# A change to a kernel

A Trainium2 kernel in raw Bass. Each change is traced through the code before it is run; then its result is given, and at the end why.

## The inputs

From the reference program:

~~~python
kernel_name = 'mk_flamingo_gated_d1_seqx_r2_279a30'
~~~

The reference program's inputs, by name, type and shape:

~~~text
x: float32 [8, 512, 512]
ctx_1024: float32 [8, 512, 512]
mask_SxS2_bk1: bool [512, 512]
g_xattn: float32 [1]
g_ffn: float32 [1]
L0_xattn_q_w: float32 [512, 512]
L0_xattn_q_b: float32 [512]
L0_xattn_k_w: float32 [512, 512]
L0_xattn_k_b: float32 [512]
L0_xattn_v_w: float32 [512, 512]
L0_xattn_v_b: float32 [512]
L0_xattn_o_w: float32 [512, 512]
L0_xattn_o_b: float32 [512]
L0_ffn_W_r: float32 [512, 512]
L0_ffn_W_k: float32 [512, 512]
L0_ffn_W_v: float32 [512, 512]
L0_ffn_mu_r: float32 [512]
L0_ffn_mu_k: float32 [512]
~~~

## The kernel

This version passes the check below. Parts that the changes do not touch are left out, as marked.

~~~python
from contextlib import ExitStack
import concourse.bass as bass
from concourse import mybir
F32 = mybir.dt.float32
F32R = mybir.dt.float32r
BF16 = mybir.dt.bfloat16
U8 = mybir.dt.uint8
I32 = mybir.dt.int32
ALU = mybir.AluOpType
ACT = mybir.ActivationFunctionType
P = 128
B, S, D = 8, 512, 512
NH, HD = 16, 32
CH = D // P
TT = S // P
GH = P // HD
GROUPS = NH // GH
TILES = GH * TT
EPS = 1e-5
SCALE = 1.0 / float(HD) ** 0.5
MASKED = 2.0 ** 100
RSQRT_MAGIC = float(0x5F3759DF)
NEWTON = 3
TERMS = 3
END = TILES + 1
def parts(kind, n, *steps):
    return {step: [(kind, n, part, len(steps))] for part, step in enumerate(steps)}
PE_SIDE = [
# ... lines 29 to 33 left out
def out_side(pe_side, lag):
    table = [{} for _ in range(GROUPS)]
    for c in range(GROUPS):
        for step, items in pe_side[c].items():
            for kind, n, part, of in items:
                if part == of - 1:
                    at = step + 1 + (lag if kind != "V" else 0)
                    table[c].setdefault(at if at < TILES else END, []).append((kind, n))
    return table
def prepare_at(nb):
    first, then = nb - 2, nb - 1
    if nb == 1:
        return {(0, 1, 15): ("xT", 2), (0, 2, 0): ("xT", 3)}
    return {(first, 3, 0): ("rows", 0), (first, 3, 2): ("rows", 1), (first, 3, 10): ("rows", 2),
            (first, 3, 12): ("rows", 3), (first, 3, 14): ("xT", 0), (then, 0, 3): ("xT", 1), (then, 0, 10): ("store", 0),
            (then, 0, 14): ("spread", 0), (then, 1, 10): ("xT", 2), (then, 1, 12): ("xT", 3)}
def stats_at(nb):
    return (None, None, (0, 0, 5), (0, 0, 9)) if nb == 1 else (
        (nb - 2, 3, 7), (nb - 2, 3, 9), (nb - 1, 0, 3), (nb - 1, 0, 5))
DIVIDE_STEP = 12
C_ITEMS, T_ITEMS = [("C", n) for n in range(CH)], [("T", n) for n in range(TT)]
PROLOGUE = C_ITEMS + T_ITEMS + [("K", 0), ("Q", 0), ("V", 0)]
SECOND = {(0, 0, 1): "K", (0, 0, 3): "Q"}
PE_SIDE_LAST = [PE_SIDE[0], PE_SIDE[1], parts("V", 3, *range(0, 6)), {}]
PE_SIDES = [PE_SIDE, PE_SIDE_LAST]
ORDER, ORDER_LAST = ([item for c in range(GROUPS) for item in
                      [i[:2] for step in range(END) for i in pe_side[c].get(step, []) if i[2] == 0] + [("R", c)]]
                     for pe_side in PE_SIDES)
ORDERS = [PROLOGUE] + [ORDER] * (B - 1) + [ORDER_LAST]
HI_SIDE, LO_SIDE = ([out_side(pe_side, lag) for pe_side in PE_SIDES] for lag in (0, 1))
S_BANKS, SIDE_BANKS = 3, 2
SM_RING, P_RING = 4, 4
AHEAD_S, AHEAD_P = 3, 2
HEAD = 1
DMA_HEAD = 16
BANDS = 3
UNIT = 256
UM = UNIT // P
LAST_SIDE = {
# ... lines 73 to 75 left out
LAST_RESIDUAL, LAST_STATS, LAST_NORM = ((2, 13), (2, END)), (2, END), (3, 3)
LAST_TURNED = ((3, 5), (3, 6))
LAST_DIFFERENCE, LAST_MIXED, LAST_SECOND_RESIDUAL = (3, 9), (3, 11), (3, 14)
LAST_BY_ACT = ((3, 4), (3, 10))
def build(nc, x, ctxT, mask, g_xattn, g_ffn, wq, bq, wk, bk, wv, bv, wo, bo, wr, wkk, wvv, mur, muk, ident_d, xT_d, out,
# ... lines 81 to 84 left out
    def sem(name):
        return keep.enter_context(nc.semaphore(name))
    def sb(stack, name, shape, dt=F32):
        return stack.enter_context(nc.sbuf_tensor(name, shape, dt))
    with keep:
        banks = [keep.enter_context(nc.psum_tensor(f"bank{i}", [P, 512], F32)) for i in range(8)]
# ... lines 91 to 133 left out
        def halves(name, *shape):
            return [sb(stage2, f"{name}{h}", [P, *shape]) for h in range(2)]
        def pair(name):
            return [sb(stage2, f"{name}_{part}", [P, CH, UNIT], F32R) for part in ("hi", "lo")]
# ... lines 138 to 177 left out
        x_ld, c_ld = [sem(f"x_ld{t}") for t in range(TT)], sem("c_ld")
        rows_ld, xT_ld = [sem("rows_ld0"), sem("rows_ld1")], [sem("xT_ld0"), sem("xT_ld1")]
        mr_copy, mr_st, mr_ld = sem("mr_copy"), sem("mr_st"), sem("mr_ld")
        x_mid, x_hat, x_hi, x_lo = sem("x_mid"), sem("x_hat"), sem("x_hi"), sem("x_lo")
        ct_hi, ct_lo = sem("ct_hi"), sem("ct_lo")
        bn_done, mv_done, root_chain, xhat_done = sem("bn_done"), sem("mv_done"), sem("root_chain"), sem("xhat_done")
        side_mm, side_hi, side_done = sem("side_mm"), sem("side_hi"), sem("side_done")
        part_st = [[sem(f"{n}_{part}_st") for part in ("hi", "lo")] for n in "qk"]
        stacked = [sem(f"{n}_stacked") for n in "qk"]
        copied = [[sem(f"{n}_copied_head{j}") for j in range(GH)] for n in "qk"]
        rows1_ld, rings_set, root_first = sem("rows1_ld"), sem("rings_set"), sem("root_first")
        second_mm, second_hi, second_lo = ([sem(f"{n}_second_{what}") for n in "qk"] for what in ("mm", "hi", "lo"))
        pv_mm = sem("pv_mm")
        s_mm, s_min, p_exp, p_tr = sem("s_mm"), sem("s_min"), sem("p_exp"), sem("p_tr")
        pt_out = [sem("pt_out_even"), sem("pt_out_odd")]
        rden_ready, rden_st, rden_ld, ctx_done = sem("rden_ready"), sem("rden_st"), sem("rden_ld"), sem("ctx_done")
        ctx_st = [sem("ctx_st0"), sem("ctx_st1")]
        w2_ld, w2r_ld = [sem("w2_ld0"), sem("w2_ld1")], sem("w2r_ld")
        o_last = [sem("o_last0"), sem("o_last1")]
        w2_hi_done, w2_lo_done = ([sem(f"w2_{what}_done{n}") for n in range(4)] for what in ("hi", "lo"))
        c2_ld, x2_ld = [sem("c2_ld0"), sem("c2_ld1")], [sem("x2_ld0"), sem("x2_ld1")]
        c2_hi, c2_lo, xb_done = sem("c2_hi"), sem("c2_lo"), sem("xb_done")
        o_mm, x1_done, bn2_done, mv2_done = sem("o_mm"), sem("x1_done"), sem("bn2_done"), sem("mv2_done")
        root_chain2, xh_done, t_mm, xT_done, carry_done = (
            sem("root_chain2"), sem("xh_done"), sem("t_mm"), sem("xT_done"), sem("carry_done"))
        diff_done, mix_done, mixhi_done, mixlo_done = sem("diff_done"), [sem("mixk"), sem("mixr")], [
            sem("mixk_hi"), sem("mixr_hi")], [sem("mixk_lo"), sem("mixr_lo")]
        k_mm, r_mm, v_mm = sem("k_mm"), sem("r_mm"), sem("v_mm")
        relu_done, kact_done, kacthi_done, kactlo_done, recept_done = (
            sem("relu_done"), sem("kact_done"), sem("kacthi_done"), sem("kactlo_done"), sem("recept_done"))
        y_done, o_done = sem("y_done"), sem("o_done")
        out_st = [sem("out_st0"), sem("out_st1")]
        def number(b, item, kinds):
            at = 0 if b is None else b + 1
            before = sum(len([i for i in order if i[0] in kinds]) for order in ORDERS[:at])
            return before + [i for i in ORDERS[at] if i[0] in kinds].index(item)
        def side_no(b, item):
            return number(b, item, "CTKQVR")
        def side_bank_of(b, item):
            if (b, item) == (None, ("V", 0)):
                return first_v_bank
            if item in T_ITEMS:
                return turn_bank[item[1]]
            if (b, item) == (B - 1, ("R", GROUPS - 1)):
                return r_bank[0]
            return side_bank[side_no(b, item) % SIDE_BANKS]
        o_bank = [side_bank_of(B - 1, item) for item in (("V", GROUPS - 1), ("R", GROUPS - 2))]
        def mm_no(b, item):
            return number(b, item, "TKQVR")
        def hi_no(b, item):
            return number(b, item, "CTKQ")
        def done(number):
            return number + 1 + SIDE_BANKS
        def listed(table, b, c, step):
            return table[is_last(b)][c].get(step, [])
        def is_last(b):
            return b == B - 1
        def column_parts(b, h, m):
            if is_last(b) and h == 1 and m == UM - 1:
                return slice(0, UNIT), slice(UNIT, D)
            return (slice(0, D),)
        def by_dve(b, c, i):
            return i % 2 == 0 and not (is_last(b) and (c, i) in LAST_BY_ACT)
        def tile_no(b, c, i):
            return b * (GROUPS * TILES) + (c * TILES + i)
        def where(c, i):
            c, i = c + i // TILES, i % TILES
            return c % 2, i // TT, i % TT
        def blocks(bank):
            return bank[:].rearrange("p (a t) -> p a t", a=TT)
        CHAIN, CHAIN_FIRST = 3 + 4 * NEWTON, 3 + 3 * NEWTON
        block = keep.enter_context(nc.Block())
        @block.sync
        def _(sp):
            def load_x(t):
                sp.dma_start(x_rows[:, t, :], x[bass.ds(t * P, P), :]).then_inc(x_ld[t], 16)
            def load_ctx(b):
                if b == 1:
                    sp.wait_ge(bn_done, 2 * TT)
                if b > 1:
                    sp.wait_ge(ct_lo, (b - 1) * CH)
                sp.dma_start(cT_raw[:], ctxT[bass.ds(b * D, D), :].rearrange("(a p) t -> p a t", p=P)).then_inc(c_ld, 16)
            def load_w(n, w):
                sp.dma_start(pT[:, n, :, :], w.rearrange("(a p) e -> p a e", p=P)).then_inc(w_ld[n], 16)
            for t in range(TT):
                load_x(t)
            sp.dma_start(ident[:], ident_d).then_inc(ident_ld, 16)
            load_w(1, wk)
            load_ctx(0)
            for t, a in ((bq_col, bq), (bk_col, bk)):
                sp.dma_start(t[:], a).then_inc(bias_ld, 16)
            load_w(0, wq)
            load_w(2, wv)
            sp.dma_start(mask_u8, mask.rearrange("(t p) k -> p t k", p=P)).then_inc(mask_ld, 16)
            sp.dma_start(bv_row[:], bv.to_broadcast([P, D])).then_inc(bv_ld, 16)
            for t, a in ((mur_col, mur), (muk_col, muk)):
                sp.dma_start(t[:], a).then_inc(small_ld, 16)
            sp.dma_start(gates[:, 0:1], g_xattn.to_broadcast([P, 1])).then_inc(small_ld, 16)
            sp.dma_start(gates[:, 1:2], g_ffn.to_broadcast([P, 1])).then_inc(small_ld, 16)
            sp.dma_start(tgbo[:], bo.to_broadcast([P, D])).then_inc(small_ld, 16)
            def copy_rows(which, j, bands, source):
                for band in bands:
                    sp.dma_start(stack[0][which][HD * band:HD * (band + 1), j, :].bitcast(F32),
                                 source[which][HD * j:HD * (j + 1), :].bitcast(F32)).then_inc(copied[which][j], 16)
            sp.wait_ge(side_done, done(side_no(None, ("C", CH - 1))))
            sp.dma_start(cT_raw[:], x[bass.ds(S, S), :].rearrange("(p t) c -> p t c", t=TT)).then_inc(rows1_ld, 16)
            sp.wait_ge(side_done, done(side_no(None, ("K", 0))))
            for j in range(GH):
                copy_rows(1, j, (0, 2), qk_hi)
                copy_rows(1, j, (1,), qk_lo)
            sp.wait_ge(side_done, done(side_no(None, ("Q", 0))))
            for j in range(2, GH):
                copy_rows(0, j, (0, 1), qk_hi)
                copy_rows(0, j, (2,), qk_lo)
            def store_second(kind):
                which = "QK".index(kind)
                sp.wait_ge(second_hi[which], 1)
                sp.dma_start(qk_dram[1, which, 0], qk_hi[which][:].bitcast(F32)).then_inc(part_st[which][0], 16)
                sp.wait_ge(second_lo[which], 1)
                sp.dma_start(qk_dram[1, which, 1], qk_lo[which][:].bitcast(F32)).then_inc(part_st[which][1], 16)
            def store(b, kind, n):
                which = "QK".index(kind)
                g = n if b is None else b * GROUPS + n
                sp.wait_ge(side_hi, hi_no(b, (kind, n)) + 1)
                sp.dma_start(qk_dram[g, which, 0], qk_hi[which][:].bitcast(F32)).then_inc(part_st[which][0], 16)
                sp.wait_ge(side_done, done(side_no(b, (kind, n))))
                sp.dma_start(qk_dram[g, which, 1], qk_lo[which][:].bitcast(F32)).then_inc(part_st[which][1], 16)
            def load_bands(g, kind):
                which = "QK".index(kind)
                sp.wait_ge(s_mm, (g - 1) * TILES + HEAD)
                for part in range(2):
                    sp.wait_ge(part_st[which][part], g * 16)
                    for band in range(BANDS):
                        if ((0, 0, 1), (0, 1, 0))[which][band] == part:
                            sp.dma_start(stack[g % 2][which][HD * band:HD * (band + 1), :, :].bitcast(F32),
                                         qk_dram[g, which, part].rearrange("(j d) t -> d j t", j=GH)).then_inc(
                                             stacked[which], 16)
            def load_turned(b, h):
                sp.dma_start(c_raw[h][:], ctx_dram[bass.ds(b * D, D), :].rearrange("(a p) t -> p a t", p=P)[
                    :, :, h * UNIT:(h + 1) * UNIT]).then_inc(c2_ld[h], 16)
            def load_rows(b, h):
                sp.dma_start(x_in[h][:], x[bass.ds(b * S + h * UNIT, UNIT), :].rearrange(
                    "(m p) c -> p m c", p=P)).then_inc(x2_ld[h], 16)
            W2 = (wo, wkk, wr, wvv)
            def load_w2r():
                sp.wait_ge(side_mm, mm_no(B - 1, ("V", 3)) + 1)
                sp.dma_start(w2r_raw[:], wr.rearrange("(a p) e -> p a e", p=P)).then_inc(w2r_ld, 16)
            def load_w2(n):
                if n == 3:
                    sp.wait_ge(w2_lo_done[0], 1)
                sp.dma_start(w2_raw[n % 3][:], W2[n].rearrange("(a p) e -> p a e", p=P)).then_inc(w2_ld[n % 3], 16)
            def load_first_xT(a):
                sp.wait_ge(side_done, done(side_no(None, ("T", TT - 1))))
                sp.dma_start(x_rows[:, 2 + a, :], xT_d[bass.ds(D + a * P, P), :]).then_inc(xT_ld[a], 16)
            def spread_first_rows():
                sp.wait_ge(mr_copy, 1)
                sp.wait_ge(root_chain, CHAIN)
                sp.dma_start(mr_dram[1].rearrange("(k p t) -> p k t", k=2, p=P), mean_rstd[:]).then_inc(mr_st, 16)
                sp.wait_ge(mr_st, 16)
                sp.dma_start(x_rows[:, 0:2, :].rearrange("p k t -> p (k t)"),
                             mr_dram[1:2, :].to_broadcast([P, 2 * S])).then_inc(mr_ld, 16)
            def store_context(b, c):
                sp.wait_ge(ctx_done, b * GROUPS + c + 1)
                sp.dma_start(ctx_dram[bass.ds(b * D + c * P, P), :], ctx_sb[:, c % 2, :]).then_inc(ctx_st[c % 2], 16)
            def store_rden(b, c):
                sp.wait_ge(side_done, done(side_no(b, ("R", c))))
                sp.dma_start(rden_dram[b * GROUPS + c].rearrange("(r q) -> r q", r=TILES),
                             rden_rows[c % 2]).then_inc(rden_st, 16)
            def spread_rden(g):
                sp.wait_ge(rden_st, (g + 1) * 16)
                sp.wait_ge(ctx_done, g)
                for j in range(GH):
                    sp.dma_start(rden_bc[j * HD:(j + 1) * HD, :],
                                 rden_dram[g:g + 1, j * S:(j + 1) * S].to_broadcast([HD, S])).then_inc(rden_ld, 16)
            def batch(b):
                more = not is_last(b)
                for c in range(GROUPS):
                    g = b * GROUPS + c
                    previous = (b, c - 1) if c else (b - 1, GROUPS - 1)
                    if c == 0 and b:
                        store(b - 1, "Q", 5)
                    if c == 1:
                        store(b, "Q", 2)
                    if c == 3 and more:
                        store(b, "K", 4)
                    if g:
                        store_rden(*previous)
                    if c == 0 and b == 0:
                        store_second("K")
                        load_bands(1, "K")
                        store_second("Q")
                        load_bands(1, "Q")
                    elif c < 3:
                        load_bands(g + 1, "K")
                        load_bands(g + 1, "Q")
                    elif more:
                        load_bands(g + 1, "Q")
                        load_bands(g + 1, "K")
                    if g:
                        spread_rden(g - 1)
                    if c == 0:
                        store(b, "K", 2)
                    if c == 1:
                        store(b, "Q", 3)
                    if c == 1 and not more:
                        load_turned(0, 0)
                        load_turned(0, 1)
                        load_w2(3)
                    if c == 2 and not more:
                        load_w2r()
                    if g:
                        store_context(*previous)
                    if c == 0 and more:
                        load_ctx(b + 1)
                    if c == 0 and b == 0:
                        for a in range(2):
                            load_first_xT(a)
                        spread_first_rows()
                    if c == 1:
                        store(b, "K", 3)
                    if c == 2 and more:
                        store(b, "Q", 4)
                    if c == 3 and more:
                        store(b, "K", 5)
                    if c == 0 and not more:
                        sp.wait_ge(x_lo, (B - 1) * CH)
                        sp.wait_ge(ct_lo, (B - 1) * CH)
                        load_w2(0)
                        load_w2(1)
                    if c == 1 and not more:
                        for which in range(2):
                            for part in range(2):
                                sp.wait_ge(part_st[which][part], (B * GROUPS - 1) * 16)
                        load_rows(0, 0)
                        load_rows(0, 1)
            for b in range(B):
                batch(b)
            sp.wait_ge(ctx_st[0], 16 * 2 * B + DMA_HEAD)
            sp.wait_ge(ctx_st[1], 16 * (2 * B - 1) + DMA_HEAD)
            store_rden(B - 1, GROUPS - 1)
            spread_rden(B * GROUPS - 1)
            def load_unit(u):
                b, h = u // 2, u % 2
                sp.wait_ge(c2_lo, u - 1)
                sp.wait_ge(x1_done, (u - 1) * UM)
                if is_last(b):
                    sp.wait_ge(ctx_st[1], 16 * 2 * B + DMA_HEAD)
                load_turned(b, h)
                load_rows(b, h)
            load_unit(2)
            def step2(b, h):
                u = b * 2 + h
                if u + 3 < 2 * B:
                    load_unit(u + 3)
                if b + h == 0:
                    store_context(B - 1, GROUPS - 1)
                if h and is_last(b):
                    for m in range(UM):
                        for part, cols in enumerate(column_parts(b, h, m)):
                            sp.wait_ge(o_last[m], part + 1)
                            sp.dma_start(out[bass.ds(b * S + h * UNIT + m * P, P), cols], o_sb[:, h, m, cols]).then_inc(
                                out_st[h], 16)
                    return
                sp.wait_ge(o_done, b * 2 + h + 1 + HEAD)
                sp.dma_start(out[bass.ds(b * S + h * UNIT, UNIT), :].rearrange("(m p) c -> p m c", p=P),
                             o_sb[:, h]).then_inc(out_st[h], 16)
            for b in range(B):
                step2(b, 0)
                step2(b, 1)
            sp.wait_ge(out_st[0], 16 * B + DMA_HEAD)
            sp.wait_ge(out_st[1], 16 * (B - 1 + UM + 1) + DMA_HEAD)
        @block.tensor
        def _(pe):
            def three_terms(dst, w_hi, w_lo, r_hi, r_lo, lhs, rhs, last=2, late=None):
                terms = [(w_hi, r_lo), (w_lo, r_hi), (w_hi, r_hi)]
                terms.append(terms.pop(last))
                for part, (left, right) in enumerate(terms):
                    if late and part == TERMS - 1:
                        late()
                    for a in range(CH):
                        mm = nc.tensor.matmul(dst, lhs(left, a), rhs(right, a), start=(part == 0 and a == 0),
                                              stop=(part == TERMS - 1 and a == CH - 1))
                return mm
            def share(total, part, of):
                return range(total * part // of, total * (part + 1) // of)
            def side(b, kind, n, part, of):
                item = (kind, n)
                bank = side_bank_of(b, item)
                if kind == "C":
                    return
                if part == 0 and kind != "T":
                    pe.wait_ge(side_done, side_no(b, item) + 1)
                if part == 0 and (b, kind, n) == (0, "V", 1):
                    pe.wait_ge(second_lo[0], 1)
                if (kind, n) == ("Q", 4):
                    pe.wait_ge(x_lo, b * CH + (share(CH * TERMS, part, of)[-1]) // TERMS + 1)
                if (kind, n) == ("K", 4):
                    pe.wait_ge(ct_lo, b * CH + (share(CH * TERMS, part, of)[-1]) // TERMS + 1)
                if kind == "T":
                    pe.wait_ge(xhat_done, n + 1)
                    for a in range(CH):
                        mm = nc.tensor.transpose(bank[:, a * P:(a + 1) * P], x_rows[:, n, a * P:(a + 1) * P], ident[:])
                if kind in "QK":
                    which = "QK".index(kind)
                    cols = slice((n % 4) * P, (n % 4 + 1) * P)
                    w_hi, w_lo, r_hi, r_lo = w1_hi[which], w1_lo[which], act_hi[which], act_lo[which]
                    for at in share(TERMS * CH, part, of):
                        left, right = ((w_hi, r_lo), (w_lo, r_hi), (w_hi, r_hi))[at % TERMS]
                        mm = nc.tensor.matmul(bank[:], left[:, at // TERMS, cols], right[:, at // TERMS, :],
                                              start=(at == 0), stop=(at == TERMS * CH - 1))
                if kind == "V":
                    for at in share(2 * TERMS * CH, part, of):
                        k, term, a = at // (TERMS * CH), at // CH % TERMS, at % CH
                        keys = 2 * (n % 2) + k
                        left, right = ((act_hi[1], w1_lo[2]), (act_lo[1], w1_hi[2]), (act_hi[1], w1_hi[2]))[term]
                        mm = nc.tensor.matmul(bank[:, k * UNIT:(k + 1) * UNIT], left[:, a, keys * P:(keys + 1) * P],
                                              right[:, a, n // 2 * UNIT:(n // 2 + 1) * UNIT],
                                              start=(term == 0 and a == 0), stop=(term == TERMS - 1 and a == CH - 1))
                if kind == "R":
                    if is_last(b) and n == GROUPS - 2:
                        pe.wait_ge(x1_done, 1)
                    pe.wait_ge(rden_ready, b * GROUPS + n + 1 + HEAD)
                    mm = nc.tensor.transpose(bank[0:TILES, 0:P], rden[:], ident[:])
                if part == of - 1:
                    mm.then_inc(side_mm, 1)
            def scores(b, c, i):
                slot, j, q = where(c, i)
                g = b * GROUPS + c + i // TILES
                if g == 0 and i % TT == 0:
                    for heads in copied:
                        pe.wait_ge(heads[j], BANDS * 16)
                if g and i % TILES == 0:
                    for bands in stacked:
                        pe.wait_ge(bands, g * BANDS * 16)
                pe.wait_ge(s_min, tile_no(b, c, i) + 1)
                nc.tensor.matmul(s_bank[tile_no(b, c, i) % S_BANKS][:], stack[slot][0][:, j, q * P:(q + 1) * P],
                                 stack[slot][1][:, j, :], start=True, stop=True).then_inc(s_mm, 1)
            def transpose_probs(b, c, i):
                pe.wait_ge(p_exp, tile_no(b, c, i) + 1 + SM_RING)
                if (b, c, i) == (0, 0, 1):
                    pe.wait_ge(side_done, done(side_no(None, ("V", 0))))
                pe.wait_ge(pt_out[i % 2], b * (GROUPS * TILES // 2) + (c * TILES + i) // 2 + HEAD)
                for a in range(TT):
                    mm = nc.tensor.transpose(pt_bank[i % 2][:, a * P:(a + 1) * P],
                                             probs[:, i % P_RING, a * P:(a + 1) * P], ident[:])
                mm.then_inc(p_tr, 1)
            def context(b, c):
                for s in range(2):
                    pe.wait_ge(pt_out[s], (b * GROUPS + c + 1) * (TILES // 2) + HEAD)
                pe.wait_ge(ctx_done, b * GROUPS + c)
                for a in range(TT):
                    for j in range(GH):
                        head = c * GH + j
                        mm = nc.tensor.matmul(pv_bank[j * HD:(j + 1) * HD, :], v_sb[:, a, head * HD:(head + 1) * HD],
                                              pT[:, j, a, :], start=(a == 0), stop=(a == TT - 1))
                mm.then_inc(pv_mm, 1)
            pe.wait_ge(ident_ld, 16)
            def product(which, n, bank, w, act_part, start=False, stop=False, ready=None):
                for a in range(CH):
                    if ready:
                        ready(a)
                    mm = nc.tensor.matmul(bank[:], w[which][:, a, n * P:(n + 1) * P], act_part[which][:, a, :],
                                          start=start and a == 0, stop=stop and a == CH - 1)
                return mm
            def first_values(keys):
                for act_part, w in ((act_hi, w1_hi), (act_lo, w1_hi), (act_hi, w1_lo)):
                    if w is w1_lo:
                        pe.wait_ge(w_lo_done, 3)
                    for a in range(CH):
                        mm = nc.tensor.matmul(first_v_bank[:, keys * UNIT:(keys + 1) * UNIT],
                                              act_part[1][:, a, keys * P:(keys + 1) * P], w[2][:, a, 0:UNIT],
                                              start=act_part is act_hi and w is w1_hi and a == 0,
                                              stop=w is w1_lo and a == CH - 1)
                return mm
            def chunk_rounded(a):
                pe.wait_ge(side_hi, hi_no(None, ("C", a)) + 1)
            def chunk_split(a):
                pe.wait_ge(side_done, done(side_no(None, ("C", a))))
            for t in range(TT):
                side(None, "T", t, 0, 1)
            k_first, q_first = side_bank_of(None, ("K", 0)), side_bank_of(None, ("Q", 0))
            pe.wait_ge(w_hi_done, 1)
            product(1, 0, k_first, w1_hi, act_hi, start=True, ready=chunk_rounded)
            pe.wait_ge(w_lo_done, 1)
            product(1, 0, k_first, w1_lo, act_hi)
            product(1, 0, k_first, w1_hi, act_lo, stop=True, ready=chunk_split).then_inc(side_mm, 1)
            product(1, 1, second_bank[1], w1_hi, act_hi, start=True)
            product(1, 1, second_bank[1], w1_lo, act_hi)
            product(1, 1, second_bank[1], w1_hi, act_lo, stop=True).then_inc(second_mm[1], 1)
            pe.wait_ge(w_hi_done, 2)
            pe.wait_ge(side_hi, hi_no(None, ("T", TT - 1)) + 1)
            product(0, 0, q_first, w1_hi, act_hi, start=True)
            pe.wait_ge(side_done, done(side_no(None, ("T", TT - 1))))
            product(0, 0, q_first, w1_hi, act_lo)
            pe.wait_ge(side_done, done(side_no(None, ("K", 0))))
            product(0, 1, second_bank[0], w1_hi, act_hi, start=True)
            pe.wait_ge(w_lo_done, 2)
            product(0, 0, q_first, w1_lo, act_hi, stop=True).then_inc(side_mm, 1)
            product(0, 1, second_bank[0], w1_hi, act_lo)
            product(0, 1, second_bank[0], w1_lo, act_hi, stop=True).then_inc(second_mm[0], 1)
            pe.wait_ge(w_hi_done, 3)
            first_values(0)
            for i in range(AHEAD_S):
                scores(0, 0, i)
            first_values(1).then_inc(side_mm, 1)
            scores(0, 0, AHEAD_S)
            def batch(b):
                for c in range(GROUPS):
                    for i in range(TILES):
                        if i and not (is_last(b) and c == GROUPS - 1 and i + AHEAD_S >= TILES):
                            scores(b, c, i + AHEAD_S)
                        for item in listed(PE_SIDES, b, c, i):
                            side(b, *item)
                        if is_last(b):
                            first_unit(c, i)
                        transpose_probs(b, c, i)
                    for item in listed(PE_SIDES, b, c, TILES):
                        side(b, *item)
# ... lines 596 to 601 left out
            def first_unit(c, i):
                for kind, n, part, of in LAST_SIDE.get(c, {}).get(i, []):
                    if kind == "X":
                        first_turned(n)
                    if kind == "O":
                        first_o_proj(n // UM, n % UM, part, of)
            def first_turned(m):
                if m == 0:
                    pe.wait_ge(x1_done, UM)
                if m == 1:
                    pe.wait_ge(side_done, done(side_no(B - 1, ("R", GROUPS - 2))))
                pe.wait_ge(xh_done, m + 1)
                for a in range(CH):
                    mm = nc.tensor.transpose(o_bank[m][:, a * P:(a + 1) * P], xh[:, m, a * P:(a + 1) * P], ident[:])
                mm.then_inc(t_mm, 1)
# ... lines 617 to 635 left out
            def transposes(b, h):
                u = b * 2 + h
                pe.wait_ge(kact_done, u * UM + HEAD)
                for m in range(UM):
                    pe.wait_ge(xh_done, u * UM + m + 1)
                    for a in range(CH):
                        mm = nc.tensor.transpose(k_bank[m][:, a * P:(a + 1) * P], xh[:, m, a * P:(a + 1) * P], ident[:])
                    mm.then_inc(t_mm, 1)
            for b in range(B):
                batch(b)
            def o_proj(b, h):
                u = b * 2 + h
                pe.wait_ge(c2_lo, u + 1)
                pe.wait_ge(x1_done, u * UM)
                for m in range(UM):
                    three_terms(o_bank[m][:], c_hi, c_lo, w2_hi[0], w2_lo[0],
                                lambda w, a: w[:, a, m * P:(m + 1) * P], lambda r, a: r[:, a, :]).then_inc(o_mm, 1)
# ... lines 653 to 665 left out
            def r_proj(b, h):
                u = b * 2 + h
                pe.wait_ge(w2_lo_done[2], 1)
                pe.wait_ge(mixhi_done[1], u + 1)
                pe.wait_ge(recept_done, u * UM + HEAD)
                if u == 0:
                    pe.wait_ge(side_done, done(side_no(B - 1, ("R", GROUPS - 1))))
                for m in range(UM):
                    three_terms(r_bank[m][:], mix_hi[1], mix_lo[1], w2_hi[2], w2_lo[2],
                                lambda w, a: w[:, a, m * P:(m + 1) * P], lambda r, a: r[:, a, :], last=1,
                                late=lambda: pe.wait_ge(mixlo_done[1], u + 1)).then_inc(r_mm, 1)
            def v_proj(b, h):
                u = b * 2 + h
                pe.wait_ge(w2_lo_done[3], 1)
                pe.wait_ge(kacthi_done, u + 1)
                pe.wait_ge(y_done, u * UM + HEAD)
                for m in range(UM):
                    for part, cols in enumerate(column_parts(b, h, m)):
                        three_terms((v_bank[m], o_bank[0])[part][:, cols], kact_hi, kact_lo, w2_hi[3], w2_lo[3],
                                    lambda w, a: w[:, a, m * P:(m + 1) * P], lambda r, a: r[:, a, cols], last=1,
                                    late=lambda: pe.wait_ge(kactlo_done, u + 1 + HEAD)).then_inc(v_mm, 1)
            def step2(b, h):
                k_proj(b, h)
                r_proj(b, h)
                if h == 0:
                    transposes(b, 1)
                elif not is_last(b):
                    transposes(b + 1, 0)
                v_proj(b, h)
                if not is_last(b):
                    o_proj(b + 1, h)
# ... lines 697 to 700 left out
        def _(act):
            def split_w(n):
                act.wait_ge(w_ld[n], 16)
                nc.scalar.mul(w1_hi[n][:], pT[:, n], -SCALE if n == 0 else 1.0).then_inc(w_hi_done, 1)
# ... lines 705 to 725 left out
            def second(kind):
                which = "QK".index(kind)
                act.wait_ge(second_mm[which], 1)
                for heads in copied[which]:
                    act.wait_ge(heads, BANDS * 16)
                nc.scalar.activation(qk_hi[which][:], second_bank[which][:], ACT.Identity,
                                     bias=(bq_neg, bk_col)[which][:, 1:2]).then_inc(second_hi[which], 1)
            def copy_queries(j):
                for band, source in enumerate((qk_hi, qk_hi, qk_lo)):
                    if j == 0 and band == 2:
                        act.wait_ge(side_done, done(side_no(None, ("Q", 0))))
                    act.dma_start(stack[0][0][HD * band:HD * (band + 1), j, :].bitcast(F32),
                                  source[0][HD * j:HD * (j + 1), :].bitcast(F32)).then_inc(copied[0][j], 16)
            def load_rows(b, t):
                act.wait_ge(x_lo, (b - 1) * CH)
                if t >= 2:
                    act.wait_ge(bn_done, b * TT + t - 1)
                act.dma_start(x_rows[:, t % 2, :],
                              x[bass.ds(b * S, S), :].rearrange("(p t) c -> t p c", t=TT)[t]).then_inc(rows_ld[t % 2], 16)
            def load_xT(b, a):
                act.wait_ge(x_lo, (b - 1) * CH + (a - 1 if a >= 2 else 0))
                act.dma_start(x_rows[:, 2 + a % 2, :], xT_d[bass.ds(b * D + a * P, P), :]).then_inc(xT_ld[a % 2], 16)
            def store_mean_rstd(b):
                act.wait_ge(mr_copy, b)
                act.wait_ge(root_chain, b * CHAIN)
                act.dma_start(mr_dram[b].rearrange("(k p t) -> p k t", k=2, p=P), mean_rstd[:]).then_inc(mr_st, 16)
            def spread_mean_rstd(b):
                act.wait_ge(mr_st, b * 16)
                act.dma_start(x_rows[:, 0:2, :].rearrange("p k t -> p (k t)"),
                              mr_dram[b:b + 1, :].to_broadcast([P, 2 * S])).then_inc(mr_ld, 16)
            def prepare(b, c, i):
                for nb in (b + 1, b + 2):
                    if nb < B and (b, c, i) in prepare_at(nb):
                        what, n = prepare_at(nb)[b, c, i]
                        if what == "rows":
                            load_rows(nb, n)
                        if what == "xT":
                            load_xT(nb, n)
                        if what == "store":
                            store_mean_rstd(nb)
                        if what == "spread":
                            spread_mean_rstd(nb)
            def exp(b, c, i):
                if i == TILES and b * GROUPS + c:
                    act.wait_ge(rden_ready, b * GROUPS + c + HEAD)
                act.wait_ge(s_min, tile_no(b, c, i) + 1 + S_BANKS)
                act.wait_ge(p_tr, tile_no(b, c, i) + 1)
                g = (c + i // TILES) % 2
                k = i % TILES
                nc.scalar.activation(probs[:, i % P_RING, :], neg_s[:, i % SM_RING, :], ACT.Exp,
                                     bias=negmax[:, k:k + 1], scale=-1.0,
                                     accum_out=den[:, g, k:k + 1]).then_inc(p_exp, 1)
            def probs_out(b, c, i):
                _, j, q = where(c, i)
                act.wait_ge(p_tr, tile_no(b, c, i) + 1 + P_RING)
                nc.scalar.copy(pT[:, j, :, q * P:(q + 1) * P], blocks(pt_bank[i % 2])).then_inc(pt_out[i % 2], 1)
# ... lines 782 to 798 left out
            def tile_step(b, c, i):
                if not (is_last(b) and c == GROUPS - 1 and i + AHEAD_P >= TILES):
                    exp(b, c, i + AHEAD_P)
                if (b, c, i) in SECOND:
                    second(SECOND[b, c, i])
                for kind, n in listed(HI_SIDE, b, c, i):
                    side(b, kind, n)
                if not by_dve(b, c, i):
                    probs_out(b, c, i)
            def batch(b):
                for c in range(GROUPS):
                    for i in range(TILES):
                        tile_step(b, c, i)
                        prepare(b, c, i)
                        if is_last(b) and (c, i) in LAST_TURNED:
                            first_turned(LAST_TURNED.index((c, i)))
                    for kind, n in listed(HI_SIDE, b, c, END):
                        side(b, kind, n)
            def first_turned(m):
                act.wait_ge(t_mm, m + 1)
                nc.scalar.copy(xT[0][:, :, 1 + m * P:1 + (m + 1) * P], blocks(o_bank[m])).then_inc(xT_done, 1)
            def context_hi(b, h):
                act.wait_ge(c2_ld[h], b * 16 + 16)
                act.wait_ge(o_mm, (b * 2 + h) * UM)
                nc.scalar.copy(c_hi[:], c_raw[h][:]).then_inc(c2_hi, 1)
            for b in range(B):
                batch(b)
            def xT_out(b, h):
                u = b * 2 + h
                if h == 1:
                    act.wait_ge(xT_done, u * UM)
                    nc.scalar.copy(xT[1][:, :, 0:1], xT[0][:, :, UNIT:UNIT + 1]).then_inc(carry_done, 1)
                for m in range(UM):
                    act.wait_ge(t_mm, u * UM + m + 1)
                    nc.scalar.copy(xT[h][:, :, 1 + m * P:1 + (m + 1) * P], blocks(k_bank[m])).then_inc(xT_done, 1)
            def mixed_hi(b, h, n):
                act.wait_ge(mix_done[n], (b * 2 + h + 1) * CH)
                nc.scalar.copy(mix_hi[n][:], mix[n][:]).then_inc(mixhi_done[n], 1)
# ... lines 837 to 864 left out
            def split_w(n):
                dve.wait_ge(w_hi_done, 1 + (1, 0, 2).index(n))
                nc.vector.scalar_tensor_tensor(out=w1_lo[n][:], in0=pT[:, n], scalar=-SCALE if n == 0 else 1.0,
                                               in1=w1_hi[n][:], op0=ALU.mult, op1=ALU.subtract).then_inc(w_lo_done, 1)
            def row_stats(b, t):
                if b == 0:
                    dve.wait_ge(x_ld[t], 16)
                    rows = x_rows[:, t, :]
                elif b == 1:
                    dve.wait_ge(rows1_ld, 16)
                    rows = cT_raw[:, t, :]
                else:
                    dve.wait_ge(rows_ld[t % 2], ((b - 2) * 2 + t // 2 + 1) * 16)
                    rows = x_rows[:, t % 2, :]
                dve.wait_ge(mv_done, b * TT)
                nc.vector.bn_stats(stats[:, t, :], rows).then_inc(bn_done, 1)
            def mean_and_variance(b):
                if b:
                    if b > 1:
                        dve.wait_ge(root_chain, (b - 1) * CHAIN)
                    dve.wait_ge(mr_copy, b - 1)
                for t in range(TT):
                    dve.wait_ge(bn_done, b * TT + t + 1)
                    nc.vector.bn_aggr(mv[:, t, :], stats[:, t, :]).then_inc(mv_done, 1)
# ... lines 889 to 916 left out
            def divide(b, c):
                g = b * GROUPS + c
                dve.wait_ge(rden_ld, (g + 1) * GH * 16)
                dve.wait_ge(pv_mm, g + 1)
                nc.vector.tensor_tensor(ctx_sb[:, c % 2, :], pv_bank[:], rden_bc[:], ALU.mult).then_inc(ctx_done, 1)
            def mask_and_min(b, c, i):
                _, _, q = where(c, i)
                k = i % TILES
                dve.wait_ge(s_mm, tile_no(b, c, i) + 1 + HEAD)
                dve.wait_ge(p_exp, tile_no(b, c, i) + 1)
                nc.vector.tensor_tensor_reduce(neg_s[:, i % SM_RING, :], s_bank[tile_no(b, c, i) % S_BANKS][:], mask_big[:, q, :], 1.0,
                                               3e38, ALU.add, ALU.min, negmax[:, k:k + 1]).then_inc(s_min, 1)
            def probs_out(b, c, i):
                _, j, q = where(c, i)
                dve.wait_ge(p_tr, tile_no(b, c, i) + 1 + P_RING)
                nc.vector.tensor_copy(pT[:, j, :, q * P:(q + 1) * P], blocks(pt_bank[i % 2])).then_inc(pt_out[0], 1)
            def reciprocals(b, c):
                g = b * GROUPS + c
                dve.wait_ge(p_exp, (g + 1) * TILES + SM_RING)
                nc.vector.reciprocal(rden[:], den[:, c % 2, :]).then_inc(rden_ready, 1)
            def second(kind):
                which = "QK".index(kind)
                dve.wait_ge(second_hi[which], 1)
                nc.vector.scalar_tensor_tensor(out=qk_lo[which][:], in0=second_bank[which][:],
                                               scalar=(bq_neg, bk_col)[which][:, 1:2], in1=qk_hi[which][:],
                                               op0=ALU.add, op1=ALU.subtract).then_inc(second_lo[which], 1)
            def inverse_root_first():
                n = [0]
                def link(ins):
                    n[0] += 1
                    ins.then_inc(root_first, 1)
                    dve.wait_ge(root_first, n[0])
# ... lines 949 to 985 left out
            def gate_bias():
                dve.wait_ge(consts, 2)
                nc.vector.tensor_scalar(tgbo[:], tgbo[:], tg[:, 0:1], None, ALU.mult).then_inc(consts, 1)
            def tile_step(b, c, i):
                if not (is_last(b) and c == GROUPS - 1 and i + AHEAD_S >= TILES):
                    mask_and_min(b, c, i + AHEAD_S)
                if (b, c, i) in SECOND:
                    second(SECOND[b, c, i])
                for kind, n in listed(LO_SIDE, b, c, i):
                    side(b, kind, n)
                if by_dve(b, c, i):
                    probs_out(b, c, i)
# ... lines 998 to 1020 left out
            def context_lo(b, h):
                dve.wait_ge(c2_hi, b * 2 + h + 1)
                nc.vector.tensor_tensor(c_lo[:], c_raw[h][:], c_hi[:], ALU.subtract).then_inc(c2_lo, 1)
# ... lines 1024 to 1044 left out
            def residual(b, h, m, bank):
                dve.wait_ge(o_mm, (b * 2 + h) * UM + m + 1)
                nc.vector.scalar_tensor_tensor(out=x1[h][:, m], in0=bank[:], scalar=tg[:, 0:1],
                                               in1=x_in[h][:, m], op0=ALU.mult, op1=ALU.add).then_inc(x1_done, 1)
            def residual_stats(b, h):
                u = b * 2 + h
                dve.wait_ge(mv2_done, u * UM)
                dve.wait_ge(xh_done, u * UM)
                for m in range(UM):
                    dve.wait_ge(x1_done, u * UM + m + 1)
                    nc.vector.bn_stats(stats2[:, m, :], x1[h][:, m]).then_inc(bn2_done, 1)
                for m in range(UM):
                    dve.wait_ge(bn2_done, u * UM + m + 1)
                    nc.vector.bn_aggr(mv2[:, m, :], stats2[:, m, :]).then_inc(mv2_done, 1)
            def residual1(b, h):
                u = b * 2 + h
                dve.wait_ge(xb_done, u + 1)
                dve.wait_ge(o_done, u - 1 + HEAD)
                for m in range(UM):
                    residual(b, h, m, o_bank[m])
                residual_stats(b, h)
            def normalise2(b, h):
                u = b * 2 + h
                dve.wait_ge(root_chain2, (u + 1) * CHAIN)
                dve.wait_ge(t_mm, u * UM)
                for m in range(UM):
                    nc.vector.tensor_scalar(xh[:, m], x1[h][:, m], mv2[:, m, 0:1], rstd2[:, m:m + 1],
                                            ALU.subtract, ALU.mult).then_inc(xh_done, 1)
            def difference(b, h):
                u = b * 2 + h
                dve.wait_ge(xT_done, (u + 1) * UM)
                if h == 1:
                    dve.wait_ge(carry_done, b + 1)
                dve.wait_ge(mix_done[1], u * CH)
                nc.vector.tensor_tensor(diff[:], xT[h][:, :, 1:1 + UNIT], xT[h][:, :, 0:UNIT],
                                        ALU.subtract).then_inc(diff_done, 1)
                dve.wait_ge(diff_done, u + 1)
            def mixed(b, h, n):
                dve.wait_ge(mixlo_done[n], b * 2 + h)
                for a in range(CH):
                    nc.vector.scalar_tensor_tensor(out=mix[n][:, a], in0=diff[:, a],
                                                   scalar=(muk_col, mur_col)[n][:, a:a + 1],
                                                   in1=xT[h][:, a, 0:UNIT], op0=ALU.mult,
                                                   op1=ALU.add).then_inc(mix_done[n], 1)
            def mixed_lo(b, h, n):
                dve.wait_ge(mixhi_done[n], b * 2 + h + 1)
                nc.vector.tensor_tensor(mix_lo[n][:], mix[n][:], mix_hi[n][:], ALU.subtract).then_inc(mixlo_done[n], 1)
# ... lines 1092 to 1150 left out
                def link(ins):
                    n[0] += 1
                    ins.then_inc(sem_, 1)
                    pool.wait_ge(sem_, base + n[0])
# ... lines 1155 to 1162 left out
            def rstd_of(b):
                pool.wait_ge(mv_done, (b + 1) * TT)
                pool.wait_ge(root_first, CHAIN_FIRST)
                pool.wait_ge(mr_st, (b - 1) * 16)
                nc.gpsimd.tensor_copy(mean_rstd[:, 0, :], mv[:, :, 0]).then_inc(mr_copy, 1)
                inverse_root((b - 1) * CHAIN, root_chain, mv[:, :, 1], var_eps[:], mean_rstd[:, 1, :], newton[:])
            def centre(b, a):
                pool.wait_ge(xT_ld[a % 2], ((b - 1) * 2 + a // 2 + 1) * 16)
                pool.wait_ge(mr_ld, b * 16)
                nc.gpsimd.tensor_tensor(x_rows[:, 2 + a % 2, :], x_rows[:, 2 + a % 2, :], x_rows[:, 0, :],
                                        ALU.subtract).then_inc(x_mid, 1)
            def scale_rows(b, a):
                pool.wait_ge(x_mid, (b - 1) * CH + a + 1)
                nc.gpsimd.tensor_tensor(x_rows[:, 2 + a % 2, :], x_rows[:, 2 + a % 2, :], x_rows[:, 1, :],
                                        ALU.mult).then_inc(x_hat, 1)
            def x_rounded(b, a):
                pool.wait_ge(x_hat, (b - 1) * CH + a + 1)
                pool.wait_ge(side_mm, mm_no(b - 1, ("Q", GROUPS - 1)) + 1)
                nc.gpsimd.tensor_copy(act_hi[0][:, a, :], x_rows[:, 2 + a % 2, :]).then_inc(x_hi, 1)
            def x_rest(b, a):
                pool.wait_ge(x_hi, (b - 1) * CH + a + 1)
                nc.gpsimd.tensor_tensor(act_lo[0][:, a, :], x_rows[:, 2 + a % 2, :], act_hi[0][:, a, :],
                                        ALU.subtract).then_inc(x_lo, 1)
            def c_rounded(b, a):
                pool.wait_ge(c_ld, b * 16 + 16)
                pool.wait_ge(side_mm, mm_no(b - 1, ("V", 3)) + 1)
                nc.gpsimd.tensor_copy(act_hi[1][:, a, :], cT_raw[:, a, :]).then_inc(ct_hi, 1)
            def c_rest(b, a):
                pool.wait_ge(ct_hi, (b - 1) * CH + a + 1)
                nc.gpsimd.tensor_tensor(act_lo[1][:, a, :], cT_raw[:, a, :], act_hi[1][:, a, :],
                                        ALU.subtract).then_inc(ct_lo, 1)
# ... lines 1194 to 1209 left out
            def add_bias(b, h):
                pool.wait_ge(x2_ld[h], b * 16 + 16)
                nc.gpsimd.tensor_tensor(x_in[h][:], x_in[h][:], tgbo[:, None, :].to_broadcast([P, UM, D]),
                                        ALU.add).then_inc(xb_done, 1)
            def inverse_root2(b, h):
                u = b * 2 + h
                pool.wait_ge(mv2_done, (u + 1) * UM)
                inverse_root(u * CHAIN, root_chain2, mv2[:, :, 1], var_eps2[:], rstd2[:], newton2[:])
            def step2(b, h):
                u = b * 2 + h
                if h and is_last(b):
                    return
                if u == 0:
                    inverse_root2(0, 1)
                if not is_last(b):
                    add_bias(b + 1, h)
                if u:
                    inverse_root2(*((b, 1) if h == 0 else (b + 1, 0)))
                pool.wait_ge(y_done, (u + 1) * UM + HEAD)
                nc.gpsimd.tensor_tensor(o_sb[:, h], o_sb[:, h], x1[h], ALU.add).then_inc(o_done, 1)
# ... lines 1230 to 1242 left out
            def first_context(h):
                pool.wait_ge(c2_ld[h], 16)
                pool.wait_ge(o_mm, h * UM)
                nc.gpsimd.tensor_copy(c_hi[:], c_raw[h][:]).then_inc(c2_hi, 1)
                pool.wait_ge(c2_hi, h + 1)
                for a in (0, 2):
                    ins = nc.gpsimd.tensor_tensor(c_lo[:, a:a + 2, :], c_raw[h][:, a:a + 2, :], c_hi[:, a:a + 2, :], ALU.subtract)
                ins.then_inc(c2_lo, 1)
            def first_bias(h):
                pool.wait_ge(x2_ld[h], 16)
                for m in range(UM):
                    ins = nc.gpsimd.tensor_tensor(x_in[h][:, m], x_in[h][:, m], tgbo[:], ALU.add)
                ins.then_inc(xb_done, 1)
# ... lines 1256 to 1270 left out
def kernel(x, ctx_1024, mask_SxS2_bk1, g_xattn, g_ffn, L0_xattn_q_w, L0_xattn_q_b, L0_xattn_k_w, L0_xattn_k_b,
# ... lines 1272 to 1276 left out
    def turned(w):
        return np.ascontiguousarray(np.asarray(w).T)
    def columns(v):
        return np.ascontiguousarray(np.asarray(v).reshape(CH, P).T)
    def row(v):
        return np.asarray(v).reshape(1, -1)
# ... lines 1283 to 1297 left out
    args = [nc.dram_tensor(name, a.shape, mybir.dt.from_np(a.dtype), kind="ExternalInput").ap()
            for name, a in arrays.items()]
    out = nc.dram_tensor("out", (B * S, D), F32, kind="ExternalOutput").ap()
    ctx_dram = nc.dram_tensor("ctx_dram", (B * D, S), F32, kind="Internal").ap()
    qk_dram = nc.dram_tensor("qk_dram", (B * GROUPS, 2, 2, P, S), F32, kind="Internal").ap()
    mr_dram = nc.dram_tensor("mr_dram", (B, 2 * S), F32, kind="Internal").ap()
    rden_dram = nc.dram_tensor("rden_dram", (B * GROUPS, TILES * P), F32, kind="Internal").ap()
# ... lines 1305 to 1308 left out
~~~

## The check

Each version is built for the chip and then run in the instruction-level simulator with its race detector on. The run must end, and the outputs must be finite and agree with the reference within bounds. A version can fail by a data race, a semaphore race, a deadlock, NaN or inf, wrong values, a read of memory that it has not written, or a refusal by the build. The simulator fills memory that was never written with NaN and refuses most reads of bytes that still belong to an earlier tile. The race detector takes semaphore waits and drains, with what follows from them, as order. Queue order serves between TensorE's matmuls and transposes, except in the row-tile case below; on another engine it does not order a compute instruction's write after an earlier compute instruction's read, whatever the distance. It also counts as data races, when nothing orders them, two engines on one PSUM bank and 32-partition quadrant, reads included; two matmuls from different row tiles of one tiling mode into one bank and quadrant; and two Pool instructions in which different Q7 cores both read or both write the same 16 partitions, the cores being counted from each operand's start partition. A wait on an engine's compute instruction covers its earlier compute instructions. Most reads of SBUF or PSUM bytes last written under another tensor's name are refused, padding included.

## Change 1, to the kernel above

~~~diff
--- before.py
+++ after.py
@@ -375,8 +375,14 @@
                         load_bands(g + 1, "K")
                     if g:
                         spread_rden(g - 1)
+                    if c == 0 and b == 0:
+                        sp.wait_ge(stacked[0], 2 * BANDS * 16)
                     if c == 0:
                         store(b, "K", 2)
+                    if c == 0 and b == 0:
+                        for a in range(2):
+                            load_first_xT(a)
+                        spread_first_rows()
                     if c == 1:
                         store(b, "Q", 3)
                     if c == 1 and not more:
@@ -389,10 +395,6 @@
                         store_context(*previous)
                     if c == 0 and more:
                         load_ctx(b + 1)
-                    if c == 0 and b == 0:
-                        for a in range(2):
-                            load_first_xT(a)
-                        spread_first_rows()
                     if c == 1:
                         store(b, "K", 3)
                     if c == 2 and more:
~~~

### Trace

1. Hunks, in order.
 - Hunk 1, in SP's `batch`: adds `sp.wait_ge(stacked[0], 2 * BANDS * 16)` for b = 0, c = 0, before `store(b, "K", 2)`. After that store it adds `load_first_xT(0)`, `load_first_xT(1)` and `spread_first_rows()`. Touched: semaphore `stacked[0]`; x_rows slots 0 to 3; mr_dram[1]; xT_ld, mr_st, mr_ld.
 - Hunk 2 removes the same block of three calls from its place after `load_ctx(b + 1)`. The waits inside the calls move with them.

2. The new threshold is BANDS = 3, so 2 * 3 * 16 = 96. The semaphore comes from `stacked = [sem(f"{n}_stacked") for n in "qk"]`, so index 0 is the query one. Its printed increment is in `load_bands`, `.then_inc(stacked[which], 16)` with `which = "QK".index(kind)`: Q raises index 0, K raises index 1.

3. How much does one `load_bands(g, "Q")` add? The row is `(0, 0, 1)`. Part 0 matches bands 0 and 1, part 1 matches band 2. That is three DMAs, 48 in all, each landing a full 16 as the Trainium skill's DMA page states for a completed DMA. A call for K adds 48 to `stacked[1]` and nothing to `stacked[0]`.

4. SP's program before the new wait, by hand for b = 0, c = 0, g = 0:
 - the prologue loads, then `copy_rows`, which increments `copied[which][j]` and not `stacked`;
 - `if g:` is false, so there is no `store_rden`;
 - the branch `if c == 0 and b == 0:` runs `store_second("K")`, `load_bands(1, "K")`, `store_second("Q")`, `load_bands(1, "Q")`;
 - `elif c < 3` is skipped, and `if g: spread_rden` is skipped.
 So `stacked[0]` can reach 48 and `stacked[1]` 48 from this code.

5. Could group 0 also have added 48 to `stacked[0]`, making 96? `scores` tests g == 0 with `for heads in copied: pe.wait_ge(heads[j], BANDS * 16)`, and the first use of `stacked` is `if g and i % TILES == 0`, with `g * BANDS * 16`, which is 48 at g = 1. Group 0's bands arrive through `copied`, by `copy_rows` and ACT's `copy_queries`. The numbering has group 1 at 48 and group 2 at 96, so 96 means that the Q bands of group 2 have landed.

6. Who issues group 2's Q bands? At c = 1, g = 1, SP runs `load_bands(g + 1, "Q")`, that is `load_bands(2, "Q")`. It stands on the same SP program, after the whole of c = 0, hence after the new wait. SP processes its program in order and cannot issue it while it is stopped at the wait. The wait needs a DMA that only a later instruction of the same engine starts.

7. Could a left-out line supply the missing 48? Parts of ACT's program are left out, lines 705 to 725 and 782 to 798 among them. An extra 48 there before group 2 would let PE's group-1 wait of 48 pass on the wrong DMAs, and the printed thresholds g * 48 match `load_bands` alone, once for each g from 1 to 31. The printed lines leave no second writer.

8. Do the earlier waits at least pass, so that this is where SP stops? `load_bands(1, ...)` waits `s_mm >= 0 * TILES + HEAD` = 1. With HEAD = 1, the offset is either set beforehand or met by the first score, and neither has been changed. `store_second` waits on `second_hi` and `second_lo`, raised by ACT and DVE from the unchanged SECOND steps. SP therefore reaches the new wait with `stacked[0]` at most 48.

9. What happens on the other engines? PE's group 1 scores pass at 48 each. Then `store(0, "K", 2)`, `load_bands(2, ...)`, `store_rden(0, 0)` and `spread_rden(0)` are never issued. DVE's `divide(0, 0)` waits `rden_ld >= GH * 16` = 64, fed only by `spread_rden`, and stops. Pool's `centre(1, 0)` waits `xT_ld[0] >= 16` and also stops, as `load_first_xT` lies behind the wait. None of these engines raises `stacked[0]`, so the stall is permanent.

10. Does the moved block bring a race that comes first? Its accesses to x_rows and mr_dram come after the blocked wait, so none is issued. Its own waits, `side_done` for T 3, `mr_copy` 1, `root_chain` CHAIN and `mr_st` 16, travel inside the calls. The new wait itself has group 1's three Q loads, 48 in all, before it and all later Q loads behind it on SP, so no semaphore race is visible.

11. Weighing: one certain fault, on every schedule. SP waits for 96 on a semaphore that its own earlier instructions bring to 48, with the next 48 behind the wait. No earlier access is altered, so the forecast is a run that never ends.

Verdict before the run: it deadlocks (chance of passing: 2 in 100).

### Result

The version deadlocked.

~~~text
DeadlockException: Deadlock detected!
simulate(): machine quiescent with 6 timeline(s) still parked — deadlock:
  Core 0: SP waits for an instruction of its own.
  Core 0: SP is stuck at I-113 (EventSemaphore, just before kernel.py:302): q_stacked (Sem141) is 48 and must be >= 96. SP I-142 (DMACopy, kernel.py:312) would add 16, but comes 17 instructions after this wait, on the same engine; 89 more instructions would add to it.
  Core 0: ACT is stuck at I-10354 (EventSemaphore, just before kernel.py:727): q_hi_st (Sem137) is 16 and must be >= 32. SP I-129 (DMACopy, kernel.py:302) would add 16, but comes 9 instructions after I-113, where SP is stuck; 29 more instructions would add to it.
  Core 0: PE is stuck at I-1599 (EventSemaphore, just before kernel.py:523): p_exp (Sem163) is 29 and must be >= 30. ACT I-10358 (Activation, kernel.py:777) would add 1, but comes 3 instructions after I-10354, where ACT is stuck; 486 more instructions would add to it.
  Core 0: DVE is stuck at I-13335 (TensorScalarPtr, kernel.py:917): side_hi (Sem135) is 12 and must be >= 13. ACT I-10355 (Activation, kernel.py:727) would add 1, but comes 1 instruction after I-10354, where ACT is stuck; 57 more instructions would add to it.
  Core 0: PL is stuck at I-16767 (EventSemaphore, just before kernel.py:1174): xT_ld0 (Sem119) is 0 and must be >= 16. ACT I-10399 (DMACopy, kernel.py:749) would add 16, but comes 27 instructions after I-10354, where ACT is stuck; 13 more instructions would add to it.
~~~

## Trying a fix

Steps 3 to 6 found this: SP's line reads q_stacked 48 against 96, with I-142, a Q load of group 2, 17 instructions behind I-113. The added `2 * BANDS * 16` needs group 2's 48 besides group 1's; the other engines' stops follow from SP's.

~~~diff
--- before.py
+++ after.py
@@ -377,5 +377,5 @@
                         spread_rden(g - 1)
                     if c == 0 and b == 0:
-                        sp.wait_ge(stacked[0], 2 * BANDS * 16)
+                        sp.wait_ge(stacked[0], BANDS * 16)
                     if c == 0:
                         store(b, "K", 2)
~~~

The three Q loads of group 1, already issued, bring the semaphore to 48, and later Q loads follow the wait on SP. The new risk is that the moved block no longer follows `load_ctx(1)` with its `bn_done` wait of 8. Its own waits on `side_done`, `mr_copy` and `root_chain` should cover the readers of x_rows, and none needs that load. A left-out user of the old order is a small remaining risk. Chance of passing: 93 in 100.

The patched version passed the check.

The run confirms that the lower threshold ends the self-wait and that the moved block passes in its new place; it was not run on a chip. The patch cures the fault and gives up no part of the change: the added wait and the moved block both stay. SP still holds `store(0, "K", 2)` and the moved loads until group 1's Q bands have landed, which is the change's own order.

## Why change 1 failed

The deciding rule is that an engine cannot issue what stands behind its own unmet wait; the code and the message show it. Before the change, the printed waits on `stacked` stood in PE's `scores`, away from SP, which issues the loads, so no wait on `stacked` in SP's own program stood before those loads. A chip would hang too (not run): the Trainium skill's hang page names unsatisfiable semaphore waits as a usual cause.

The trace in hindsight. The trace's forecast was right and by the true cause. Steps 3 to 6 decided it.

Step 9 is false in "DVE's `divide(0, 0)` waits `rden_ld >= GH * 16` = 64, fed only by `spread_rden`, and stops". The message has DVE stuck on side_hi, 12 where 13 is needed, because ACT is stuck on q_hi_st, 16 where 32 is needed. Its Pool claim holds: xT_ld0 is 0 and must be >= 16.

Step 7 left open an unseen ACT writer of `stacked[0]`; the message settles it. The value stays at 48, and I-142 with 89 more instructions would add to it: 90 in all, which is the three Q loads of each of the groups 2 to 31, all issued by SP.

To carry over. When a wait is added to an engine's own program, count the increments that can come without passing it, from that engine and from the others. If they fall short of the threshold, because the rest stand behind the wait or depend on what does, the wait never ends. Here the group number times 48 gives the threshold, and only group 1 had been issued.
